# A change to a kernel

A Trainium2 kernel in raw Bass. Each change is traced through the code before it is run; then its result is given, and at the end why.

## The inputs

From the reference program:

~~~python
kernel_name = 'mk_pixart_seq_d4_seqx_r4_1579e8'
~~~

The reference program's inputs, by name, type and shape:

~~~text
x: float32 [2, 1024, 256]
cond_1024: float32 [2, 256]
ctx_1024: float32 [2, 77, 256]
mask_BxS2_bf1: bool [2, 77]
mask_SxS_bk0: bool [1024, 1024]
L0_xcond_w_ada: float32 [256, 2304]
L0_xcond_b_ada: float32 [2304]
L0_xcond_w_qkv: float32 [256, 768]
L0_xcond_b_qkv: float32 [768]
L0_xcond_w_so: float32 [256, 256]
L0_xcond_b_so: float32 [256]
L0_xcond_w_q: float32 [256, 256]
L0_xcond_b_q: float32 [256]
L0_xcond_w_kv: float32 [256, 512]
L0_xcond_b_kv: float32 [512]
L0_xcond_w_co: float32 [256, 256]
L0_xcond_b_co: float32 [256]
L0_xcond_w_m1: float32 [256, 2048]
L0_xcond_b_m1: float32 [2048]
L0_xcond_w_m2: float32 [1024, 256]
L0_xcond_b_m2: float32 [256]
L1_xcond_ln_gamma: float32 [256]
L1_xcond_ln_beta: float32 [256]
L1_xcond_Wq: float32 [256, 256]
L1_xcond_Wk: float32 [256, 256]
L1_xcond_Wv: float32 [256, 256]
L1_xcond_router_W: float32 [768, 3]
L1_xcond_router_b: float32 [3]
L1_xcond_e_w1: float32 [3, 768, 512]
L1_xcond_e_b1: float32 [3, 512]
L1_xcond_e_w2: float32 [3, 512, 256]
L1_xcond_e_b2: float32 [3, 256]
L1_xcond_gate_w1: float32 [768, 256]
L1_xcond_gate_b1: float32 [256]
L1_xcond_gate_w2: float32 [256, 256]
L1_xcond_gate_b2: float32 [256]
L1_xcond_out_w: float32 [256, 256]
L1_xcond_out_b: float32 [256]
L2_xcond_adaLN_W: float32 [256, 2304]
L2_xcond_adaLN_b: float32 [2304]
L2_xcond_norm1_w: float32 [256]
L2_xcond_qkv_W: float32 [256, 768]
L2_xcond_attn_out_W: float32 [256, 256]
L2_xcond_normc_w: float32 [256]
L2_xcond_cq_W: float32 [256, 256]
L2_xcond_ck_W: float32 [256, 256]
L2_xcond_cv_W: float32 [256, 256]
L2_xcond_co_W: float32 [256, 256]
L2_xcond_norm2_w: float32 [256]
L2_xcond_mlp_W1: float32 [256, 1024]
L2_xcond_mlp_b1: float32 [1024]
L2_xcond_mlp_W2: float32 [1024, 256]
L2_xcond_mlp_b2: float32 [256]
L3_xcond_W_mod: float32 [256, 1536]
L3_xcond_b_mod: float32 [1536]
L3_xcond_W_qkv: float32 [256, 768]
L3_xcond_b_qkv: float32 [768]
L3_xcond_W_proj: float32 [256, 256]
L3_xcond_b_proj: float32 [256]
L3_xcond_W_qc: float32 [256, 256]
L3_xcond_b_qc: float32 [256]
L3_xcond_W_kvc: float32 [256, 512]
L3_xcond_b_kvc: float32 [512]
L3_xcond_W_cproj: float32 [256, 256]
L3_xcond_b_cproj: float32 [256]
L3_xcond_W_mlp1: float32 [256, 1024]
L3_xcond_b_mlp1: float32 [1024]
L3_xcond_W_mlp2: float32 [1024, 256]
L3_xcond_b_mlp2: float32 [256]
~~~

## The kernel

This version passes the check below. Parts that the changes do not touch are left out, as marked.

~~~python
from contextlib import ExitStack
import numpy as np
import concourse.bass as bass
from concourse import mybir
F32 = mybir.dt.float32
BF16 = mybir.dt.bfloat16
U8 = mybir.dt.uint8
I32 = mybir.dt.int32
ALU = mybir.AluOpType
ACT = mybir.ActivationFunctionType
AX_X = mybir.AxisListType.X
P = 128
B = 2
S = 1024
# ... lines 15 to 20 left out
LC = 77
# ... lines 22 to 27 left out
TPB = BLK // P
# ... lines 29 to 39 left out
TAKEN = -3.0e38
# ... lines 41 to 59 left out
class Count:
    def __init__(self, sem, step=1):
        self.sem, self.step, self.value, self.at, self.final = sem, step, 0, {}, False
    def tick(self, key):
        self.value += self.step
        assert not self.final or self.at[key] == self.value, (self.sem.name, key)
        self.at[key] = self.value
        return self.sem, self.step
    def also(self, key, of):
        self.at[key] = self.at[of]
# ... lines 70 to 72 left out
    def latest(self):
# ... lines 74 to 78 left out
        self.ap, self.left = ap, free
# ... lines 80 to 84 left out
        self.aps, self.left, self.at, self.final = aps, [()] * len(aps), {}, False
    def take(self, i, key, *left):
        slot = Slot(self.aps[i], self.left[i])
        self.left[i] = left
        self.at[key] = slot
        return slot
# ... lines 91 to 93 left out
        self.left, self.final = [()] * len(self.aps), True
class Mute:
    def then_inc(self, *args):
        return self
    def wait_ge(self, *args):
        return self
# ... lines 100 to 107 left out
    def wait_ge(self, sem, value):
        assert value > 0
        if self.met.get(sem.name, 0) < value:
            self.met[sem.name] = value
            self.e.wait_ge(sem, value)
# ... lines 113 to 115 left out
class Stage:
    beats = 1
# ... lines 118 to 123 left out
    def pool(self, po):
        return iter(())
# ... lines 126 to 148 left out
def build_program(nc, a, out):
    with ExitStack() as ctx:
# ... lines 151 to 180 left out
        s_left = slots([r[:, 0:8 * LC].rearrange("p (a i n) -> p a i n", a=2, i=4) for r in topk_room])
        s_exp = slots([r[:, 8 * LC:12 * LC].rearrange("p (i n) -> p i n", i=4) for r in topk_room])
        top8 = slots([sb(f"top{i}", [P, 4, 3, 8]) for i in range(2)])
# ... lines 184 to 232 left out
        dense, turned = count("dense"), count("turned")
        probs, evac = count("probs"), count("evac")
        maxima, vec = count("maxima"), count("vec")
        pool_done = count("pool_done")
# ... lines 237 to 296 left out
        class Start(Stage):
# ... lines 298 to 309 left out
            def vector(self, ve):
# ... lines 311 to 315 left out
                ve.e.tensor_scalar(scondT[:, :, :], scondT[:, :, :], 0.5, 0.5, ALU.mult, ALU.add).then_inc(*vec.tick("sigmoid"))
                ve.wait_ge(*vec["sigmoid"])
                ve.e.tensor_tensor(scondT[:, :, :], scondT[:, :, :], condT[:, :, :], ALU.mult).then_inc(*vec.tick("silu"))
                for i, name in ((0, "L0_b_qkv"), (2, "L0_b_q"), (4, "L3_b_qkv"), (6, "L3_b_qc")):
                    c = COLS[name]
                    ve.e.tensor_scalar(bq[:, i:i + 2], cols[:, c:c + 2], 0.25, None, ALU.mult).then_inc(*vec.tick(("bq", i)))
                ve.e.tensor_scalar(half_cols[:, :], cols[:, :], 0.5, None, ALU.mult).then_inc(*vec.tick("half"))
                yield
            def scalar(self, ac):
                ac.wait_ge(*ld_cond["all"])
                ac.e.activation(scondT[:, :, :], condT[:, :, :], ACT.Tanh, scale=0.5).then_inc(*evac.tick("tanh_cond"))
                yield
            def pool(self, po):
                for i, (q, k) in enumerate(((q_buf[0], k_buf[0]), (q_buf[1], k_buf[1]), (window_q, window_k))):
                    if i:
                        po.wait_ge(*pool_done.latest)
                    po.e.memset(k[BIAS_ROW:STACK, :, :], -1.0).then_inc(*pool_done.tick(("k_rows", i, 0)))
                    po.wait_ge(*pool_done["k_rows", i, 0])
                    po.wait_ge(*pool_done.latest)
                    po.e.memset(k[BIAS_ROW:BIAS_ROW + 1, :, :], 0.0).then_inc(*pool_done.tick(("k_rows", i)))
                    po.wait_ge(*pool_done.latest)
                    po.e.memset(q[BIAS_ROW:BIAS_ROW + 1, :, :], 1.0).then_inc(*pool_done.tick(("q_rows", i)))
                po.wait_ge(*pool_done.latest)
                po.e.memset(V[:, :, :, D:DV], 1.0).then_inc(*pool_done.tick("V_ones"))
                po.wait_ge(*pool_done.latest)
                po.e.memset(V_high[:, :, :, D:DV], 1.0).then_inc(*pool_done.tick("V_high_ones"))
                for b in range(B):
                    po.wait_ge(*pool_done.latest)
                    po.e.memset(Vx[b][:, :, D:DV], 1.0).then_inc(*pool_done.tick(("Vx_ones", b)))
                    po.wait_ge(*pool_done.latest)
                    po.e.memset(kx_stack[b][BIAS_ROW:STACK, :, :], -1.0).then_inc(*pool_done.tick(("kx_rows", b, 0)))
                    po.wait_ge(*pool_done["kx_rows", b, 0])
                    po.wait_ge(*pool_done.latest)
                    po.e.memset(kx_stack[b][BIAS_ROW:BIAS_ROW + 1, :, :], 0.0).then_inc(*pool_done.tick(("kx_rows", b)))
                yield
# ... lines 351 to 357 left out
        class Mods(Stage):
# ... lines 359 to 443 left out
            def finish(self, ve, p, lo, hi):
                if self.name == "anchor":
                    if p == len(self.pieces) - 1:
                        ve.wait_ge(*vec[self.name, "copy", p])
                        ve.e.tensor_scalar(half_anchor[:, :, :], anchor1[:, :, :], 0.5, None, ALU.mult).then_inc(
                            *vec.tick("half_anchor"))
                    return
                for i, (_, sc) in enumerate(NORMS[self.name]):
# ... lines 452 to 458 left out
                    if self.name == "L2":
                        ve.wait_ge(*vec[self.name, "plus", i])
                        for c in range(CC):
                            col = COLS[("L2_n1", "L2_nc", "L2_n2")[i]] + c
                            ve.e.tensor_scalar(m[:, sc + c, :], m[:, sc + c, :], cols[:, col:col + 1], None, ALU.mult).then_inc(
# ... lines 464 to 474 left out
        def newton_step(ve, key, y, v, w, n):
            ve.e.tensor_tensor(w, y, y, ALU.mult).then_inc(*vec.tick((key, "root", n)))
            ve.wait_ge(*vec[key, "root", n])
            ve.e.scalar_tensor_tensor(out=w, in0=w, scalar=-0.5, in1=v, op0=ALU.mult, op1=ALU.mult).then_inc(
                *vec.tick((key, "root", n + 1)))
            ve.wait_ge(*vec[key, "root", n + 1])
            ve.e.scalar_tensor_tensor(out=y, in0=w, scalar=1.5, in1=y, op0=ALU.add, op1=ALU.mult).then_inc(
                *vec.tick((key, "root", n + 2)))
        def inverse_root(ve, key, y, room, var, eps):
# ... lines 484 to 489 left out
            ve.e.tensor_scalar(y.bitcast(I32), w.bitcast(I32), -1, ROOT_GUESS, ALU.mult, ALU.add).then_inc(
# ... lines 491 to 501 left out
        class Norm(Stage):
# ... lines 503 to 511 left out
            def vector(self, ve):
# ... lines 513 to 526 left out
                for t in self.tiles:
# ... lines 528 to 530 left out
                    ve.e.tensor_scalar(z.ap[:, 0:C], x[b][:, t, :], mv[b][:, t, 0:1], rstd[b][:, t:t + 1],
                                       ALU.subtract, ALU.mult).then_inc(*vec.tick((key, "z", t)))
# ... lines 533 to 555 left out
            def scalar(self, ac):
# ... lines 557 to 562 left out
                for t in self.tiles:
                    bl, i = divmod(t, TPB)
                    if i == TPB - 1:
                        ac.wait_ge(*turned[key, t])
                        for c in range(CC):
# ... lines 568 to 570 left out
                            for src, to, at, n in runs:
                                m = ac.e.activation(hT[b][:, to, c, at:at + n], banks[key, bl, c].ap[:, src:src + n], ACT.Identity,
                                                    scale=self.scale(c), bias=self.shift(c))
# ... lines 574 to 577 left out
        class Parts(Stage):
# ... lines 579 to 610 left out
            def scalar(self, ac):
# ... lines 612 to 614 left out
                for n, (c, bl) in enumerate(self.items):
# ... lines 616 to 620 left out
                    ac.e.activation(t.ap[:, :], banks[k].ap[:, :], ACT.Identity, scale=self.scale, bias=self.bias(c)).then_inc(
# ... lines 622 to 628 left out
            def pool(self, po):
                yield from rest(2 * self.pace)
                for c, bl in self.items:
                    if self.rope:
                        k = (self.key, c, bl)
                        t = work[k, "t"].ap[:, :]
                        po.wait_ge(*ld_rope["all"])
                        po.wait_ge(*vec[k, "shuffled"])
                        po.wait_ge(*pool_done.latest)
                        po.e.tensor_tensor(t, t, cosT, ALU.mult).then_inc(*pool_done.tick((k, "cos")))
                    yield from rest(2 * self.pace)
# ... lines 640 to 648 left out
            def split(self, ve, c, bl):
                k = (self.key, c, bl)
                t, p = work[k, "t"].ap[:, :], part_slots[k]
                if self.rope:
# ... lines 653 to 659 left out
                    ve.e.tensor_tensor(r.ap[:, :], r.ap[:, :], sinT, ALU.mult).then_inc(*vec.tick((k, "sin")))
# ... lines 661 to 745 left out
        class Attending(Stage):
# ... lines 747 to 750 left out
            def group(self, beat, lag, n):
                g, i = divmod(beat - self.lead - lag, self.period)
                return (g, i) if 0 <= g < self.groups and i < n else None
# ... lines 754 to 776 left out
            def finish_copy(self, ac, g):
# ... lines 778 to 781 left out
                ac.e.activation(f_slot.ap[:, :], banks[self.key, "pv", g].ap[:, :], ACT.Copy).then_inc(*evac.tick((self.key, "sum", g)))
# ... lines 783 to 789 left out
            def finish_out(self, ve, g):
# ... lines 791 to 800 left out
                for half in blocks_of(self.blk):
                    a0 = half * PAIR if self.blk is None else 0
                    ve.e.tensor_tensor(
                        o_view[self.b][:, half * TPB:(half + 1) * TPB, at:at + n * D].rearrange("p t (h d) -> p t h d", d=D),
                        v4[:, :, a0:a0 + n, 0:D], d.ap[:, :, a0:a0 + n].unsqueeze(3).to_broadcast([P, TPB, n, D]), ALU.mult).then_inc(
                        *vec.tick((self.key, "out", g, half)))
                    vec.also((self.key, "out", g), (self.key, "out", g, half))
        class Attention(Attending):
# ... lines 809 to 849 left out
            def sync(self, sp):
                for g in range(self.depth):
                    self.load(sp, g)
                for beat in range(self.beats):
                    if now := self.group(beat, self.rows_at + 2, 1):
# ... lines 855 to 863 left out
                    if now := self.group(beat, self.exp_at + self.n, 1):
# ... lines 865 to 867 left out
            def tensor(self, pe):
                turns = 0
                for beat in range(self.beats):
                    if now := self.group(beat, 0, self.n):
                        self.max_tile(pe, *now, turns)
                        turns += 1
                    if now := self.group(beat, self.rows_at + 1, 1):
# ... lines 875 to 882 left out
                    if now := self.group(beat, self.exp_at, self.n):
                        self.exp_tile(pe, *now)
                    if now := self.group(beat, self.pv_at, self.n):
                        if now[1] % 4 == 0:
                            self.pv(pe, now[0], now[1] // 4)
                    if now := self.group(beat, self.fin_at + self.late, 1):
                        g = now[0]
                        bank = banks.take(self.bank("max", turns), (self.key, "turn", g), (vec, (self.key, "out", g)))
# ... lines 891 to 893 left out
            def max_tile(self, pe, g, i, turn):
                bank = banks.take(self.bank("max", turn), (self.key, "max", g, i), (maxima, (self.key, g, i)))
# ... lines 896 to 914 left out
            def exp_tile(self, pe, g, i):
# ... lines 916 to 918 left out
                bank = banks.take(self.bank("exp", n), (self.key, "exp", g, i), (probs, (self.key, g, i)))
# ... lines 920 to 936 left out
            def pv(self, pe, g, kt):
# ... lines 938 to 946 left out
                for i in range(4 * kt, 4 * kt + 4):
# ... lines 948 to 950 left out
                    pe.wait_ge(*probs[self.key, g, i])
# ... lines 952 to 961 left out
            def scalar(self, ac):
                for beat in range(self.beats):
                    if now := self.group(beat, self.exp_at, self.n):
# ... lines 965 to 969 left out
                        ac.e.activation(p.ap[0:self.nk, :], banks[self.key, "exp", g, i].ap[0:self.nk, :], ACT.Exp).then_inc(
                            *probs.tick((self.key, g, i)))
                    if now := self.group(beat, self.fin_at, 1):
                        self.finish_copy(ac, now[0])
                    yield
            def vector(self, ve):
                for beat in range(self.beats):
                    if now := self.group(beat, self.fin_at + self.late + 1, 1):
                        self.finish_out(ve, now[0])
                    if now := self.group(beat, self.rows_at + 2, 1):
# ... lines 980 to 988 left out
                    if now := self.group(beat, 0, self.n):
                        self.max_of(ve, *now)
                    if now := self.group(beat, self.rows_at, 1):
# ... lines 992 to 1034 left out
        class TopK(Attending):
            lead, period, depth, lane, blk = 5, 16, 2, lane_a, None
            max_banks, exp_banks, pv_banks = (0, 1), (2, 3), (4,)
            def __init__(self, units, stacks_free):
                self.units, self.stacks_free = units, stacks_free
                self.groups = sum(u.groups for u in units)
                self.beats = self.lead + self.period * self.groups + 11
            def at(self, g):
                return self.units[g // 4], g % 4
# ... lines 1044 to 1048 left out
            def sync(self, sp):
                for g in range(self.depth):
                    self.load(sp, g)
                for beat in range(self.beats):
                    if now := self.group(beat, 14, 1):
# ... lines 1054 to 1056 left out
            def tensor(self, pe):
                turns = 0
                for beat in range(self.beats):
                    if now := self.group(beat, 0, 16):
                        if now[1] % 4 == 0:
                            self.scores(pe, *self.at(now[0]), now[1] // 4)
                    if now := self.group(beat, 7, 16):
                        if now[1] % 4 == 0:
                            self.turn(pe, *self.at(now[0]), now[1] // 4, turns)
                            turns += 1
                    if now := self.group(beat, 20, 1):
                        self.pv(pe, *self.at(now[0]))
                    if now := self.group(beat, 22, 1):
                        u, g = self.at(now[0])
                        bank = banks.take(self.bank("exp", turns), (u.key, "turn", g), (vec, (u.key, "out", g)))
                        u.finish_turn(pe, g, bank)
                        turns += 1
                    yield
# ... lines 1075 to 1081 stand in the diff
                pe.wait_ge(*ld_q[g % 2][u.key, g])
                for done, key in u.keys_ready:
                    pe.wait_ge(*done[key])
                q = of_four(q_stacks[u.key, g].ap)
                for i in range(TPB):
                    m = pe.e.matmul(bank.ap[:, i * LC:(i + 1) * LC], q[0:ROWS, n, i * P:(i + 1) * P],
                                    kx_stack[u.b][0:ROWS, g * u.heads + n, :], start=True, stop=True)
                m.then_inc(*max_scores.tick(k))
            def turn(self, pe, u, g, n, turns):
                k = (u.key, g, n)
                bank = banks.take(self.bank("exp", turns), (k, "turn"), (probs, (k, "turned")))
# ... lines 1093 to 1099 stand in the diff
            def pv(self, pe, u, g):
                bank = banks.take(4, (u.key, "pv", g), (evac, (u.key, "sum", g)))
                work.take(self.lane.work[6], (u.key, "sum", g), (turned, (u.key, "sum", g)))
                for f in bank.free:
                    pe.wait_ge(*f)
                for done, key in u.v_ready:
                    pe.wait_ge(*done[key])
                for n in range(4):
                    k = (u.key, g, n)
                    pe.wait_ge(*probs[k, "turned"])
# ... lines 1110 to 1112 left out
            def scalar(self, ac):
                for done, key in self.stacks_free:
                    ac.wait_ge(*done[key])
                for beat in range(self.beats):
                    if now := self.group(beat, 2, 16):
                        if now[1] % 4 == 0:
                            u, g = self.at(now[0])
# ... lines 1120 to 1125 stand in the diff
                                                bias=top8[k].ap[:, i, 2, 0:1]).then_inc(*probs.tick((k, i)))
                    if now := self.group(beat, 7, 16):
                        if now[1] % 4 == 0:
                            u, g = self.at(now[0])
                            k = (u.key, g, now[1] // 4)
                            for f in work[k, "prob"].free:
                                ac.wait_ge(*f)
                            ac.wait_ge(*turned[k])
                            ac.e.activation(work[k, "prob"].ap[0:LC, :], banks[k, "turn"].ap[0:LC, :], ACT.Copy).then_inc(
                                *probs.tick((k, "turned")))
                    if now := self.group(beat, 21, 1):
# ... lines 1137 to 1139 left out
            def vector(self, ve):
                for done, key in self.stacks_free:
                    ve.wait_ge(*done[key])
                for beat in range(self.beats):
                    if now := self.group(beat, 1, 16):
                        u, g = self.at(now[0])
                        self.keep_16(ve, (u.key, g, now[1] // 4), now[1] // 4, now[1] % 4)
                    if now := self.group(beat, 23, 1):
# ... lines 1148 to 1153 stand in the diff
                if step == 0:
                    top = top8.take(n % 2, k, (probs, (k, TPB - 1)))
                    for f in top.free:
                        ve.wait_ge(*f)
# ... lines 1158 to 1165 stand in the diff
                        ve.e.max(top8[k].ap[:, i, 1, :], left[:, 0, i, :]).then_inc(*vec.tick((k, "top", 1, i)))
                else:
                    turn = step // 2
                    for f in s_left[k].free:
                        ve.wait_ge(*f)
                    for i in range(TPB):
                        ve.wait_ge(*vec[k, "top", turn, i])
# ... lines 1173 to 1184 stand in the diff
                for done, key in self.row_free:
                    sp.wait_ge(*done[key])
                if self.gate is not None:
                    n, at = self.gate
                    sp.wait_ge(*st_mod[n])
                    sp.e.dma_start(tmc[r][:, 0, :], rows_dram[n][b, at:at + C].partition_broadcast(P)).then_inc(
# ... lines 1191 to 1195 left out
            def pre_add(self, po):
# ... lines 1197 to 1200 left out
                if self.gate is not None:
                    po.wait_ge(*pool_done.latest)
                    po.e.tensor_tensor(tmc[r][:, 1, :], tmc[r][:, 1, :], tmc[r][:, 0, :], ALU.mult).then_inc(
                        *pool_done.tick((self.key, "row")))
                    po.wait_ge(*pool_done[self.key, "row"])
                for t in self.tiles:
                    po.wait_ge(*vec[self.norm.key, "z", t])
                    po.wait_ge(*pool_done.latest)
# ... lines 1209 to 1212 left out
            def rows_left(self):
                left = []
                if self.gate is not None:
                    left.append((vec, (self.key, "y", self.tiles[-1] - 1)))
                if self.bias is not None:
                    left.append((pool_done, (self.key, "pre", self.tiles[-1])))
                return left
            def add_vector(self, ve, tp, bank, y):
# ... lines 1221 to 1231 left out
                ve.e.tensor_tensor(y.ap[:, :].rearrange("p (t f) -> p t f", t=2), src, tmc[r][:, 0:1, :].to_broadcast([P, 2, C]),
                                   ALU.mult).then_inc(*vec.tick((self.key, "y", tp)))
            def add_pool(self, po, tp, y):
# ... lines 1235 to 1240 left out
                po.wait_ge(*pool_done.latest)
# ... lines 1242 to 1249 left out
        class OutProject(Adding):
            def __init__(self, lane, b, name, wname, attn, norm, gate, bias, row_free, roll=False, blk=None, r=None):
# ... lines 1252 to 1254 left out
                if roll:
                    self.steps = [("turn", bl, c) for bl in range(NB) for c in range(CC)]
                    self.steps += [("pair", tp, i) for tp in range(0, NT, 2) for i in range(2)]
                else:
                    self.steps = []
                    for bl in blocks_of(blk):
                        self.steps += [("turn", bl, c) for c in range(CC)]
                        self.steps += [("pair", bl * TPB + tp, i) for tp in range(0, TPB, 2) for i in range(2)]
                self.beats = len(self.steps) + 2
            def pool(self, po):
                self.pre_add(po)
                yield
                for what, tp, i in self.steps:
                    yield
                    if what == "pair" and i == 1 and self.gate is not None:
                        self.add_pool(po, tp, work[self.key, "y", tp])
            def tensor(self, pe):
# ... lines 1272 to 1274 left out
                for what, at, i in self.steps:
                    if what == "turn":
# ... lines 1277 to 1311 left out
            def scalar(self, ac):
                for what, bl, c in self.steps:
                    if what == "turn":
# ... lines 1315 to 1319 left out
                        for to, src, at, n in runs:
                            for f in work[self.key, to, c].free:
                                ac.wait_ge(*f)
                            m = ac.e.activation(work[self.key, to, c].ap[:, at:at + n], banks[k].ap[:, src:src + n], ACT.Copy)
# ... lines 1324 to 1331 left out
        class Mlp(Adding):
            def __init__(self, lane, b, name, norm, gated_unit, gate, bias, row_free, blk=None, r=None):
# ... lines 1334 to 1341 left out
                self.beats = (len(self.blocks) * self.nj + 1) * self.per + 3
            def at(self, beat):
                n, i = divmod(beat, self.per)
                return (self.blocks[n // self.nj], n % self.nj, i) if 0 <= n < len(self.blocks) * self.nj else (0, 0, None)
# ... lines 1346 to 1348 left out
            def pool(self, po):
                self.pre_add(po)
                for beat in range(self.beats):
                    bl, j, i = self.at(beat - self.per)
                    if j == self.nj - 1 and i == self.per - 1:
                        for tp in (bl * TPB, bl * TPB + 2):
                            self.add_pool(po, tp, work[self.key, "y", tp])
                    yield
            def tensor(self, pe):
# ... lines 1358 to 1361 left out
                for beat in range(self.beats):
# ... lines 1363 to 1404 left out
            def scalar(self, ac):
                for beat in range(self.beats):
                    bl, j, i = self.at(beat)
                    key = (self.key, bl, j, 0)
                    if i == 1:
# ... lines 1410 to 1415 left out
                        if self.gated_unit:
                            ac.e.activation(act.ap[:, :], banks[key].ap[:, :], ACT.Tanh, scale=0.5, bias=half).then_inc(
# ... lines 1418 to 1423 left out
                        ac.e.activation(hid.ap[:, :], banks[key].ap[:, :], ACT.Identity, scale=0.5, bias=half).then_inc(
                            *evac.tick((key, "half")))
                    if i == 3 and not self.gated_unit:
                        act = work[key, "act"].ap[:, :]
                        ac.wait_ge(*vec[key, "cubic"])
                        ac.e.activation(act, act, ACT.Tanh, scale=float(2 * 0.044715 * np.sqrt(2 / np.pi))).then_inc(
                            *evac.tick((key, "tanh")))
                    yield
            def vector(self, ve):
                for beat in range(self.beats):
                    bl, j, i = self.at(beat)
                    if i == 2:
                        key = (self.key, bl, j, 0)
                        act, hid = work[key, "act"].ap[:, :], work[key, "hid"].ap[:, :]
                        if self.gated_unit:
                            ve.wait_ge(*evac[key, "half"])
                            ve.e.scalar_tensor_tensor(out=hid, in0=act, scalar=1.0, in1=hid, op0=ALU.add, op1=ALU.mult).then_inc(
                                *vec.tick((key, "silu")))
                        else:
                            ve.wait_ge(*evac[key, "half"])
                            ve.e.scalar_tensor_tensor(out=act, in0=act, scalar=1 / 0.044715, in1=hid, op0=ALU.add, op1=ALU.mult).then_inc(
                                *vec.tick((key, "cubic")))
                    if i == 5 and self.gated_unit:
# ... lines 1447 to 1450 left out
                        ve.e.scalar_tensor_tensor(out=hid, in0=banks[key].ap[:, :], scalar=cols[:, self.c1 + 8 + j:self.c1 + 9 + j],
                                                  in1=hid, op0=ALU.add, op1=ALU.mult).then_inc(*vec.tick((key, "hid")))
                    bl, j, i = self.at(beat - self.per)
                    if i == 0 and not self.gated_unit:
# ... lines 1455 to 1457 left out
                        ve.e.scalar_tensor_tensor(out=hid, in0=act, scalar=1.0, in1=hid, op0=ALU.add, op1=ALU.mult).then_inc(
# ... lines 1459 to 1464 left out
        class Context(Stage):
# ... lines 1466 to 1510 left out
            def scalar(self, ac):
                for c in range(CC):
# ... lines 1513 to 1520 left out
                    for dst, event in ((t.ap[:, 0:B * LC], "t"), (p.ap[:, 0, 0:B * LC], "p0")):
                        ac.e.activation(dst, banks[k].ap[:, 0:B * LC], ACT.Identity, scale=1.0, bias=bias).then_inc(
                            *evac.tick((k, event)))
                    yield
            def vector(self, ve):
                n = B * LC
                for b in range(B):
                    if self.masked:
                        ve.wait_ge(*ld_const["all"])
                        ve.e.tensor_scalar(kx_row[b][:, :], key_u8[:, b, :], 1.0, -MASKED, ALU.subtract, ALU.mult).then_inc(
# ... lines 1531 to 1555 left out
            def pool(self, po):
                if self.rows_pool:
                    for b in range(B):
                        for done, key in self.kx_free[b]:
                            po.wait_ge(*done[key])
                        po.wait_ge(*pool_done.latest)
                        po.e.memset(kx_stack[b][BIAS_ROW:BIAS_ROW + 1, :, :], 0.0).then_inc(*pool_done.tick((self.key, "rows", b)))
                yield
# ... lines 1564 to 1599 left out
        class ContextNorm(Stage):
            beats = 3
# ... lines 1602 to 1626 left out
            def vector(self, ve):
                yield
                for b in range(B):
# ... lines 1630 to 1639 left out
                    ve.e.tensor_scalar(z, z, cst[b][:, 6:7], cst[b][:, 9:10], ALU.subtract, ALU.mult).then_inc(*vec.tick((k, "z")))
                yield
            def scalar(self, ac):
# ... lines 1643 to 1646 left out
                for b in range(B):
                    ac.wait_ge(*turned["ctx_norm", b])
                    ac.e.activation(ctxT[:, :, b, :], banks["ctx_norm", b].ap[:, 0:CC * LC].rearrange("p (c l) -> p c l", c=CC),
                                    ACT.Copy).then_inc(*evac.tick(("ctx_norm", b)))
                yield
        class Mask(Stage):
            beats = 10
# ... lines 1654 to 1664 left out
            def vector(self, ve):
                yield
                ve.wait_ge(*ld_mask["mask"])
                for i in range(NT):
                    yield
                    ve.e.tensor_scalar(mask_bias[:, i, :], mask_u8[:, i, :], 1.0, -MASKED, ALU.subtract, ALU.mult).then_inc(
# ... lines 1671 to 1673 left out
        class QueryRows(Stage):
            def __init__(self, after):
                self.after = after
            def pool(self, po):
                for done, key in self.after:
                    po.wait_ge(*done[key])
                for i in range(2):
                    po.wait_ge(*pool_done.latest)
                    po.e.memset(xq_stacks.aps[i][BIAS_ROW:BIAS_ROW + 1, :, :], 1.0).then_inc(*pool_done.tick(("xq_rows", i)))
                yield
        class KeyRows(Stage):
            def __init__(self, name, keys, queries, after):
                self.name, self.keys, self.queries, self.after = name, keys, queries, after
            def pool(self, po):
                for done, key in self.after:
                    po.wait_ge(*done[key])
                for i, k in enumerate(self.keys):
                    po.wait_ge(*pool_done.latest)
                    po.e.memset(k[BIAS_ROW:STACK, :, :], -1.0).then_inc(*pool_done.tick((self.name, i, 0)))
                    po.wait_ge(*pool_done[self.name, i, 0])
                    po.wait_ge(*pool_done.latest)
                    po.e.memset(k[BIAS_ROW:BIAS_ROW + 1, :, :], 0.0).then_inc(*pool_done.tick((self.name, i, 1)))
                    pool_done.also((self.name, i), (self.name, i, 1))
                for i, q in enumerate(self.queries):
                    po.wait_ge(*pool_done.latest)
                    po.e.memset(q[BIAS_ROW:BIAS_ROW + 1, :, :], 1.0).then_inc(*pool_done.tick((self.name, i, 2)))
                    pool_done.also((self.name, i), (self.name, i, 2))
                yield
        class Ones(Stage):
            def __init__(self, name, v, after):
                self.name, self.v, self.after = name, v, after
            def pool(self, po):
                for done, key in self.after:
                    po.wait_ge(*done[key])
                po.wait_ge(*pool_done.latest)
                po.e.memset(self.v[:, :, :, D:DV], 1.0).then_inc(*pool_done.tick(self.name))
                yield
        class Prototypes(Stage):
            beats = 13
# ... lines 1713 to 1723 left out
            def tensor(self, pe):
# ... lines 1725 to 1754 left out
                turn = 1
# ... lines 1756 to 1765 left out
            def scalar(self, ac):
                n = B * LC
                yield
                for i, (key, done, width) in enumerate((("wq", turned, CC * C), ("k", dense, CC * n), ("v", dense, CC * n))):
# ... lines 1770 to 1772 left out
                    ac.e.activation(self.room(i)[:, 0:width], banks["proto", key].ap[:, 0:width], ACT.Copy).then_inc(
# ... lines 1774 to 1776 left out
                ac.e.activation(wq_k1.rearrange("p c b l -> p (c b l)"), banks["proto", "scores"].ap[:, 0:CC * n], ACT.Copy).then_inc(
                    *evac.tick(("proto", "scores")))
                for name, width in self.wide:
                    yield
                    ac.wait_ge(*dense["proto", name])
                    for b in range(B):
                        ac.e.activation(wt[name][0:LC, CC + b, :], banks["proto", (name, b)].ap[0:LC, 0:width], ACT.Copy).then_inc(
# ... lines 1784 to 1786 left out
        class Experts(Adding):
# ... lines 1788 to 1819 left out
            def tensor(self, pe):
# ... lines 1821 to 1887 left out
                for n in range(E * self.nj + 1):
                    ex, j = divmod(n, self.nj)
# ... lines 1890 to 1953 left out
            def down(self, pe, ex, j, pair):
                key = self.key
                if j == 0:
# ... lines 1957 to 1959 left out
                    pe.wait_ge(*ld_w[f"L1w2_{ex}"][f"L1w2_{ex}"])
                pe.wait_ge(*vec[(key, ex, j), "hid"])
# ... lines 1962 to 1966 left out
                if pair:
                    m.then_inc(*dense.tick(((key, ex, j), "down")))
                else:
                    m.then_inc(*dense.tick(((key, ex, j), "down", 0)))
            def silu_scalar(self, ac, k2, col):
# ... lines 1972 to 1977 left out
                ac.e.activation(act.ap[:, :], banks[k2].ap[:, :], ACT.Tanh, scale=0.5, bias=bias).then_inc(*evac.tick((k2, "act")))
                for f in hid.free:
                    ac.wait_ge(*f)
                ac.e.activation(hid.ap[:, :], banks[k2].ap[:, :], ACT.Identity, scale=0.5, bias=bias).then_inc(*evac.tick((k2, "half")))
            def silu_vector(self, ve, k2):
                act, hid = work[k2, "act"].ap[:, :], work[k2, "hid"].ap[:, :]
                ve.wait_ge(*evac[k2, "half"])
                ve.e.scalar_tensor_tensor(out=hid, in0=act, scalar=1.0, in1=hid, op0=ALU.add, op1=ALU.mult).then_inc(*vec.tick((k2, "hid")))
            def scalar(self, ac):
# ... lines 1987 to 1991 left out
                ac.e.activation(w4, w4, ACT.Exp, scale=float(C) ** -0.5).then_inc(*evac.tick((key, "w", "exp")))
# ... lines 1993 to 1998 left out
                ac.e.activation(wT.ap[0:LC, :], banks[key, "w"].ap[0:LC, :], ACT.Copy).then_inc(*evac.tick((key, "w")))
# ... lines 2000 to 2010 left out
                ac.e.activation(prow[:, :, :], prow[:, :, :], ACT.Exp, scale=1.0).then_inc(*evac.tick((key, "p", "exp")))
# ... lines 2012 to 2017 left out
                ac.e.activation(pT.ap[0:E, :], banks[key, "p"].ap[0:E, :], ACT.Copy).then_inc(*evac.tick((key, "p")))
# ... lines 2019 to 2021 left out
                for tp in range(0, TPB, 2):
                    ac.wait_ge(*dense[key, "bias", tp])
                    ac.e.activation(routed[:, tp:tp + 2, :], banks[key, ("bias", tp)].ap[:, :].rearrange("p (t f) -> p t f", t=2),
                                    ACT.Copy).then_inc(*evac.tick((key, "bias", tp)))
                yield
                for n in range(E * self.nj + 1):
                    yield from rest(2)
                    if n < E * self.nj:
                        ex, j = divmod(n, self.nj)
# ... lines 2031 to 2037 left out
                for c in range(CC):
# ... lines 2039 to 2042 left out
                    ac.e.activation(rT.ap[:, :], banks[key, "rT", c].ap[:, :], ACT.Copy).then_inc(*evac.tick((key, "rT", c)))
                    yield
                for tp in range(0, TPB, 2):
# ... lines 2046 to 2049 left out
                    ac.e.activation(y, y, ACT.Tanh, scale=0.5).then_inc(*evac.tick((key, "y", tp)))
                    yield
                    yield
            def softmax(self, ve, what, src, dst, n, mx, sm):
# ... lines 2054 to 2063 left out
                ve.e.tensor_tensor(dst, dst, sm.unsqueeze(2).to_broadcast([P, TPB, n]), ALU.mult).then_inc(*vec.tick((key, what, "soft")))
            def vector(self, ve):
# ... lines 2066 to 2081 left out
                for n in range(E * self.nj + 1):
                    ex, j = divmod(n, self.nj)
# ... lines 2084 to 2087 left out
                    if n and j == 0:
                        for i in range(TPB):
                            if i == 0:
                                ve.wait_ge(*dense[(key, ex - 1, self.nj - 1), "down", 0])
                            if i == 2:
                                ve.wait_ge(*dense[(key, ex - 1, self.nj - 1), "down"])
                            if ex == 1:
                                ve.wait_ge(*evac[key, "bias", 2])
                            else:
                                ve.wait_ge(*vec[key, "routed", ex - 2, i])
                            ve.e.scalar_tensor_tensor(
                                out=routed[:, i, :], in0=banks[key, "acc", ex - 1, i // 2].ap[:, (i % 2) * C:(i % 2 + 1) * C],
                                scalar=prow[:, i, ex - 1:ex], in1=routed[:, i, :], op0=ALU.mult, op1=ALU.add).then_inc(
                                *vec.tick((key, "routed", ex - 1, i)))
# ... lines 2102 to 2109 left out
                for tp in range(0, TPB, 2):
# ... lines 2111 to 2126 left out
                    ve.e.tensor_scalar(y, y, 0.5, 0.5, ALU.mult, ALU.add).then_inc(*vec.tick((key, "sigmoid", tp)))
                    ve.wait_ge(*vec[key, "sigmoid", tp])
                    ve.wait_ge(*vec[key, "o", tp, "b"])
                    ve.e.tensor_tensor(y, r, y, ALU.mult).then_inc(*vec.tick((key, "out", tp)))
            def pool(self, po):
                yield from rest(self.beats - 1)
                for tp in range(0, TPB, 2):
                    t = self.bl * TPB + tp
                    po.wait_ge(*vec[self.norm.key, "z", t + 1])
                    po.wait_ge(*vec[self.key, "out", tp])
                    xt = x[self.b][:, t:t + 2, :]
                    po.wait_ge(*pool_done.latest)
                    po.e.tensor_tensor(xt, xt, work[self.key, "y", tp].ap[:, :].rearrange("p (t f) -> p t f", t=2), ALU.add).then_inc(
                        *pool_done.tick((self.key, "x", t)))
                yield
# ... lines 2142 to 2201 left out
        prototypes, before = Prototypes(lane_d), None
        last_win = [(exp_scores, (S_[1]["win"].key, 7, 3))]
        for b in range(B):
            st, rows = S_[b], S_[b]["rows"]
            in_lane = (lane_d, lane_a)[b]
            for bl in range(NB):
                top = st["topk", bl] = TopKBlock(b, bl, st["xq"], context0, [(dense, (st["xq"].key, 1, bl))])
                co = st["co", bl] = OutProject(in_lane, b, "L0co", "L0co", top, st["n2"], ("L0", 5 * C), a["L0_b_co"], rows, blk=bl)
# ... lines 2210 to 2304 left out
        load_l2so = Load(["L2so"], (dense, (two_["so"].key, NT - 2)))
        load_l2q = Load(["L2q"], (dense, (two_["xq"].key, 1, 1)))
        load_l2kv = Load(["L2k", "L2v"], (dense, (context0.key, "v", B - 1)))
        load_l2co = Load(["L2co"], (dense, (two_["co", 1].key, NT - 2)))
        after_l1 = [(dense, (two_["e", 1].key, "o", 2)), (dense, (two_["e", 1].key, "g", 2)), (dense, (two_["e", 1].key, "all"))]
        load_l2m = Load(["L2m1", "L2m2"], *after_l1)
        load_l3 = Load(["L3qkv", "L3so", "L3q", "L3kv", "L3co"], *after_l1)
# ... lines 2312 to 2318 stand in the diff
        third = KeyRows("third", [third_k], [third_q], [(exp_scores, (two_["self2"].key, 7, 31)), (maxima, (two_["self2"].key, 7, 31))])
        query_rows = QueryRows([(vec, ((two_["q2"].key, 1, 1), "sum"))])
        v_high2 = Ones("V_high_ones2", V_high, after_l1)
        v_late = Ones("V_late_ones", V_late, [(dense, (two_["co2"].key, NT - 2))])
        phases = [
            ([], [Start(mods["L0"])]),
# ... lines 2325 to 2331 left out
            ([topk_rest], of(0, ("co", 0), ("n3", 0), ("mlp", 0)) + [prototypes]
             + of(0, ("e", 0, "n"), ("e", 0)) + [early(0, ("co", 1))] + of(0, ("co", 1), ("n3", 1), ("mlp", 1)),
             [Rest(1), load_l1, load_l1m, Rest(3 * (load_l1.beats + load_l1m.beats))]),
# ... lines 2335 to 2346 left out
        def tensor_program(pe):
            for lanes in phases:
                weave(*[[(s.tensor(pe), s.beats) for s in lane] for lane in lanes])
        def vector_program(ve):
            for lanes in phases:
                weave(*[[(s.vector(ve), s.beats) for s in lane] for lane in lanes])
        def scalar_program(ac):
            for lanes in phases:
                weave(*[[(s.scalar(ac), s.beats) for s in lane] for lane in lanes])
        def pool_program(po):
            for lanes in phases:
                weave(*[[(s.pool(po), s.beats) for s in lane] for lane in lanes])
        def sync_program(sp):
            for lanes in phases:
                weave(*[[(s.sync(sp), s.beats) for s in lane] for lane in lanes])
# ... lines 2362 to 2406 left out
~~~

## The check

Each version is built for the chip and then run in the instruction-level simulator with its race detector on. The run must end, and the outputs must be finite and agree with the reference within bounds. A version can fail by a data race, a semaphore race, a deadlock, NaN or inf, wrong values, a read of memory that it has not written, or a refusal by the build. The simulator fills memory that was never written with NaN and refuses most reads of bytes that still belong to an earlier tile.

## Change 1, to the kernel above

~~~diff
--- before.py
+++ after.py
@@ -1075,7 +1075,7 @@
             def scores(self, pe, u, g, n):
                 k = (u.key, g, n)
                 bank = banks.take(self.bank("max", n), k, (probs, (k, TPB - 1)), (vec, (k, "left", 0, TPB - 1)))
-                s_left.take(n % 2, k, (vec, (k, "kept")))
+                s_left.take(n % 2, k, (pool_done, (k, "kept")))
                 s_exp.take(n % 2, k, (turned, k))
                 for f in bank.free:
                     pe.wait_ge(*f)
@@ -1093,7 +1093,7 @@
                 work.take(self.lane.work[(g * 4 + n) % 6], (k, "prob"), (pv_sums, k))
                 for f in bank.free:
                     pe.wait_ge(*f)
-                pe.wait_ge(*vec[k, "kept"])
+                pe.wait_ge(*pool_done[k, "kept"])
                 for i in range(TPB):
                     m = pe.e.transpose(bank.ap[0:LC, i * P:(i + 1) * P], s_exp[k].ap[:, i, :], ident[:, :])
                 m.then_inc(*turned.tick(k))
@@ -1120,6 +1120,10 @@
                             k = (u.key, g, now[1] // 4)
                             for f in s_exp[k].free:
                                 ac.wait_ge(*f)
+                            ac.wait_ge(*vec[k, "top", 0, TPB - 1])
+                            ac.e.activation(top8[k].ap[:, :, 2, 0:1], top8[k].ap[:, :, 0, 0:1], ACT.Copy, scale=-1.0).then_inc(
+                                *probs.tick((k, "low")))
+                            ac.wait_ge(*probs[k, "low"])
                             ac.wait_ge(*vec[k, "left", 0, TPB - 1])
                             for i in range(TPB):
                                 ac.e.activation(s_exp[k].ap[:, i, :], banks[k].ap[:, i * LC:(i + 1) * LC], ACT.Exp,
@@ -1148,6 +1152,23 @@
                         u, g = self.at(now[0])
                         u.finish_out(ve, g)
                     yield
+            def pool(self, po):
+                for beat in range(self.beats):
+                    if now := self.group(beat, 5, 16):
+                        if now[1] % 4 == 0:
+                            u, g = self.at(now[0])
+                            k = (u.key, g, now[1] // 4)
+                            left, ex = s_left[k].ap, s_exp[k].ap
+                            po.wait_ge(*vec[k, "left", 1, TPB - 1])
+                            po.wait_ge(*pool_done.latest)
+                            po.e.tensor_scalar(left[:, 1, :, :], left[:, 1, :, :], TAKEN, None, ALU.is_equal).then_inc(
+                                *pool_done.tick((k, "taken")))
+                            po.wait_ge(*pool_done[k, "taken"])
+                            po.wait_ge(*probs[k, TPB - 1])
+                            po.wait_ge(*pool_done.latest)
+                            po.e.tensor_tensor(ex[:, :, :], ex[:, :, :], left[:, 1, :, :], ALU.mult).then_inc(
+                                *pool_done.tick((k, "kept")))
+                    yield
             def keep_16(self, ve, k, n, step):
                 sc = banks[k].ap[:, 0:TPB * LC].rearrange("p (i n) -> p i n", n=LC)
                 left = s_left[k].ap
@@ -1158,8 +1179,6 @@
                     ve.wait_ge(*max_scores[k])
                     for i in range(TPB):
                         ve.e.max(top.ap[:, i, 0, :], sc[:, i, :]).then_inc(*vec.tick((k, "top", 0, i)))
-                    ve.wait_ge(*vec[k, "top", 0, TPB - 1])
-                    ve.e.tensor_scalar(top.ap[:, :, 2, 0:1], top.ap[:, :, 0, 0:1], -1.0, None, ALU.mult).then_inc(*vec.tick((k, "low")))
                 elif step == 2:
                     for i in range(TPB):
                         ve.wait_ge(*vec[k, "left", 0, i])
@@ -1173,12 +1192,6 @@
                         ve.e.match_replace(out=left[:, turn, i, :], in_to_replace=top8[k].ap[:, i, turn, :],
                                            in_values=sc[:, i, :] if turn == 0 else left[:, 0, i, :], imm_value=TAKEN).then_inc(
                             *vec.tick((k, "left", turn, i)))
-                    if turn:
-                        ve.wait_ge(*probs[k, TPB - 1])
-                        ve.wait_ge(*vec[k, "left", 1, TPB - 1])
-                        ex = s_exp[k].ap
-                        ve.e.scalar_tensor_tensor(out=ex[:, :, :], in0=left[:, 1, :, :], scalar=TAKEN, in1=ex[:, :, :],
-                                                  op0=ALU.is_equal, op1=ALU.mult).then_inc(*vec.tick((k, "kept")))
         class Adding(Stage):
             def load_rows(self, sp):
                 b, r = self.b, self.r
@@ -2312,7 +2325,7 @@
         load_l3m = Load(["L3m1", "L3m2"], (pv_sums, (two_["self2"].key, 7, "all")), *after_l1)
         mask = Mask([(dense, (two_["mlp", 1].key, "all")), (dense, (two_["mlp", 1].key, "ups"))])
         top_last = two_["topk", 1].key
-        topk_left = [(turned, (top_last, 3, n)) for n in range(2, 4)] + [(vec, ((top_last, 3, 3), "kept"))]
+        topk_left = [(turned, (top_last, 3, n)) for n in range(2, 4)] + [(pool_done, ((top_last, 3, 3), "kept"))]
         topk_first = TopK(of(0, ("topk", 0)), last_win)
         topk_rest = TopK(of(0, ("topk", 1)) + of(1, ("topk", 0), ("topk", 1)), last_win)
         k_rows2 = KeyRows("k_rows2", k_buf, (), topk_left)
~~~

### Trace

1. The hunks, in order.
- `scores`: the release left on an `s_left` slot changes from `(vec, (k, "kept"))` to `(pool_done, (k, "kept"))`.
- `turn`: TensorE waits on `pool_done[k, "kept"]` before transposing `s_exp[k]` into an "exp" bank.
- `scalar`: new wait on `vec[k, "top", 0, TPB - 1]`, a Copy activation with `scale=-1.0` from `top8[:, :, 0, 0:1]` to `top8[:, :, 2, 0:1]`, tick and wait `probs[k, "low"]`.
- New `pool` method at lag 5: `is_equal` in place on `left[:, 1]` (tick "taken"), multiply into `ex` (tick "kept"), both on `pool_done`.
- `keep_16` step 0: the VectorE negation and its wait are removed.
- `keep_16` step 3: two waits and the fused `scalar_tensor_tensor` are removed.
- `topk_left`: last entry moves to `pool_done`.

2. Beats. `lead` = 5, `period` = 16. `s_left` and `s_exp` have `i=4` and `top8` is `[P, 4, 3, 8]`, so TPB = 4. For group G and head n, with base = 16G + 4n: `scores` at 5 + base; vector steps 0 to 3 at 6 to 9 + base; Exp at 7 + base; pool at 10 + base; `turn` and the probability Copy at 12 + base. Slots are `n % 2`. For `topk_rest`, groups = 12 if each unit holds the 4 that `g // 4` assumes, so beats = 5 + 192 + 11 = 208. The last pool trip is at 10 + 176 + 12 = 198, inside the loop.

3. The negation on ScalarE. Is column 0 written before the read? `ve.e.max(top.ap[:, i, 0, :], ...)` ticks `(k, "top", 0, i)` for i = 0 to 3, and ScalarE waits on the tick of i = 3; each tick counts up by one on an in-order engine, so that value covers all four. The Exp reads `bias=top8[k].ap[:, i, 2, 0:1]` behind `ac.wait_ge(*probs[k, "low"])`, which closes the same-engine read after write.

4. Is column 2 overwritten while the previous holder (n − 2) still reads it? Step 0 waits on `top.free`, which is `probs[k', TPB - 1]`, before the max; ScalarE's wait on "top" inherits that. VectorE steps 1 to 3 read `[i, 0, :]` and write and read `[i, 1, :]`; none touches `[i, 2, 0]`, so the bytes are disjoint in SBUF. The wait on `top.free` does order column 0 of the next holder too: the "low" read of k' precedes its Exp ticks on `probs`.

5. Legality of the Copy. Both operands are SBUF, shape `[128, 4, 1]`, step 24 elements, immediate scale. The value is −1 × max, exact in fp32, as `-1.0, ALU.mult` was. The Trainium skill, "ScalarE: Activation LUTs", states that an activation computes func(scale·in + bias) and that copy is in every table set, so the scale applies and no switch away from Exp arises.

6. Extra `probs` ticks. All waits read their value through keys, `probs[k, i]`, `probs[k, "turned"]`, recorded by `tick`, so they shift together. Each k adds one tick: 16 × 16 = 256 more if all four units have four groups. The `vec` count loses two per k.

7. The pool operands. `left` and `ex` are views of `topk_room`; `ex` is a transpose input of TensorE, which reads SBUF, and `left` is cut from the same rows. No bank is touched. The dtype stands in left-out lines. `is_equal` against the immediate `TAKEN` gives 1.0 where `match_replace` wrote `imm_value=TAKEN`, then `ex × mask`: the product the fused op formed. The Trainium skill does not say which ALU operations GpSimd accepts; the printed pool code shows only `memset`, and `tensor_tensor` with `mult` and `add`.

8. Pool against its producers. `left[:, 1]` is written by step 3, all four i, ticks "left", 1, i; pool waits on i = 3. `ex` is written by the four Exps; pool waits `probs[k, TPB - 1]`. The Trainium skill, "GPSIMD Engine Reference", warns that consecutive Pool instructions are no barrier; `po.wait_ge(*pool_done[k, "taken"])` and the `pool_done.latest` waits stand between every neighbour. `Start` ticks `pool_done` earlier, so `latest` is above 0.

9. In-place write of `left[:, 1]`. Does VectorE read it afterwards? Step 2 reads `left[:, 0]`, step 3 reads `left[:, 0]` and writes `left[:, 1]`. No later reader exists besides the pool multiply.

10. Slot reuse of `s_left`. For n = 2, step 1 at beat 15 waits `s_left[k].free`, now `pool_done[(n=0), "kept"]` from beat 10. That covers pool's reads of `left[:, 1]`, and VectorE's reads of `left[:, 0]` through "left", 1, 3. For G = 1, n = 0 (beat 23) it is G = 0, n = 2 (beat 18). Slot reuse of `s_exp` waits `turned[k']`, which follows "kept" through the changed wait in `turn`.

11. Waits removed from VectorE.
- `vec[k, "top", 0, 3]`: step 1 waits `vec[k, "top", turn, i]` per i itself.
- `probs[k, TPB - 1]`: `top8` reuse has it in `top.free`; bank reuse has it in the `banks.take` of `scores`. VectorE's score reads against the Exp reads of one bank stay apart by `ac.wait_ge(*vec[k, "left", 0, TPB - 1])`.
- `vec[k, "left", 1, 3]`: step 3 of n reads `top8[i, 1]` and column 1 is rewritten by step 2 of n + 2. Before that, step 1 of n + 2 waits "kept" of n, which follows "left", 1, 3. Column 0, rewritten at step 0 of n + 2, was read at step 1 of n, ahead of the Exp of n and so of `top.free`. Both are ordered.

12. Deadlock within the stage. Pool at 10 + base waits on vector beat 9 and scalar beat 7. Its consumers are TensorE at 12 + base and VectorE at 15 + base. Every new edge points from a lower beat to a higher one. ScalarE's new wait at beat 7 points to vector beat 6.

13. Deadlock across lanes. `weave` interleaves each engine's lanes by `s.beats`. The base `pool` returned `iter(())`; the new one yields once per beat, as `tensor` and `vector` do, so it lands at the matching place. `OutProject.pool` yields 1 + len(steps) times and `Experts.pool` works at its last beat; their waits are on work of the same or earlier beats. A pool instruction of the other lane that waits on a later beat could block "kept"; none printed does. `weave` and `pre_add`'s first lines are left out.

14. `topk_left`. `(top_last, 3, 3)` matches the key `k = (u.key, 3, 3)` ticked by pool. `KeyRows.pool` now waits on its own semaphore, a value reached earlier in its queue provided it sits after `topk_rest`; the phase lines are left out. "kept" of n = 3 follows the last VectorE access to `left` and, by count, n = 2. A remaining wait on `vec[..., "kept"]` or "low" does not appear in the printed lines.

15. Weighing. No race, cycle or unwritten read follows from the printed lines. The riskiest new access is pool's in-place write and read of `left[:, 1]` before the slot is refilled, closed by `s_left.take(n % 2, k, (pool_done, (k, "kept")))`. The open risks are a refusal of `is_equal` on GpSimd, then a cross-lane cycle through the pool queue. The version is expected to pass.

Verdict before the run: it passes the check (chance of passing: 70 in 100).

### Result

The version passed the check. It also gave the right result on a Trainium2 chip.

## Why change 1 passed

A near version failed with a data race:

~~~text
PsumBankConflict: PSUM bank conflict (core 0): Activation READ(bank0) and the earlier DVE READ(bank0) both use PSUM bank 0, partitions 0-31, and nothing orders them: the earlier instruction is DVE instruction #388 and engine Activation is only synchronized with DVE instructions through #384.
Prior Instruction I-14468 : DVE MatchReplace wait:S[vec]>=320 out=[dt.float32@k_stack0_set+231:[[1024, 128], [1, 77]]] in=[dt.float32@top0_set+72:[[96, 128], [1, 8]], dt.float32@bank0_set+231:[[512, 128], [1, 77]]] imm_value=-3e+38  update:S[vec]++1
[cut]
~~~

From that version to this one:

~~~diff
--- before.py
+++ after.py
@@ -1125,4 +1125,5 @@
                                 *probs.tick((k, "low")))
                             ac.wait_ge(*probs[k, "low"])
+                            ac.wait_ge(*vec[k, "left", 0, TPB - 1])
                             for i in range(TPB):
                                 ac.e.activation(s_exp[k].ap[:, i, :], banks[k].ap[:, i * LC:(i + 1) * LC], ACT.Exp,
~~~

The riskiest place is the score bank `banks[k]`, which VectorE and ScalarE both read. VectorE reads it in `ve.e.max` and in the first `match_replace` (`in_values=sc[:, i, :] if turn == 0`). ScalarE reads it in the Exp activations.

The new waits on `vec[k, "top", 0, TPB - 1]` and `probs[k, "low"]` cover only the four max reads. The four `match_replace` reads come after them, and only `ac.wait_ge(*vec[k, "left", 0, TPB - 1])` orders those ahead of the Exp.

The near version lacks that line. Its message names a DVE `MatchReplace` reading `bank0_set+231`. That is i = 3, since 3 × 77 = 231, with `top0_set+72` = 3 × 24. The other party is an Activation read of bank 0, likely the first Exp. Activation was synchronized through #384 and the read is #388, a gap that fits the four `match_replace` instructions.

The rule comes from the Trainium skill, "PSUM — Partial Sum Buffer", and the message agrees with it: two engines on one bank and quadrant collide, even read against read. The near version on a chip: not run.

The mask moved to GpSimd is held by `s_left.take(n % 2, k, (pool_done, (k, "kept")))` and by the changed wait in `turn`.

The trace in hindsight. Step 11 decided it, naming `ac.wait_ge(*vec[k, "left", 0, TPB - 1])` as what keeps VectorE's score reads apart from the Exp reads. Step 15 ranked the `left[:, 1]` refill as riskiest, but the near run failed at the bank. Step 6 miscounts, without effect on the verdict: `probs[k, "low"]` ticks once per `k`, and four units of four groups with four values of n give 16 × 4 = 64 more ticks, not 256. Steps 2, 6, 7, 13 and 14 rested on left-out lines or assumed sizes: the group counts, the dtype, `weave` and the phase order. The pass and the correct chip run settle the two open doubts. `is_equal` on GpSimd builds and gives the right mask, and no cycle forms through the pool queue.

To carry over. When a change adds a new cross-engine wait in front of a ScalarE read of a PSUM bank, check that the waits cover the last VectorE read of that bank, not only the first ones, because read against read also collides.
